# A change to a kernel

A Trainium2 kernel in Tile. Each change is traced through the code before it is run; then its result is given, and at the end why.

## The inputs

From the reference program:

~~~python
kernel_name = 'mk_cond_seq_d2_seqx_r2_9f001e'
~~~

The reference program's inputs, by name, type and shape:

~~~text
x: float32 [8, 512, 512]
cond_1024: float32 [8, 512]
mask_BxSxSx11_ik0: int32 [8, 512, 512, 11]
L0_cond_W_self: float32 [512, 1024]
L0_cond_b_self: float32 [512]
L0_cond_w_bias: float32 [11]
L0_cond_b_bias: float32 []
L0_cond_Wq: float32 [2, 512, 512]
L0_cond_bq: float32 [2, 512]
L0_cond_Wk: float32 [2, 512, 512]
L0_cond_bk: float32 [2, 512]
L0_cond_Wout: float32 [2, 16, 32, 512]
L0_cond_bout: float32 [2, 512]
L1_cond_ln_g: float32 [512]
L1_cond_ln_b: float32 [512]
L1_cond_Wg: float32 [512, 512]
L1_cond_bg: float32 [512]
L1_cond_Wb: float32 [512, 512]
L1_cond_bb: float32 [512]
L1_cond_Wqkv: float32 [1536, 512]
L1_cond_bqkv: float32 [1536]
L1_cond_Wp: float32 [512, 512]
L1_cond_bp: float32 [512]
L1_cond_W1: float32 [2048, 512]
L1_cond_b1: float32 [2048]
L1_cond_W2: float32 [512, 2048]
L1_cond_b2: float32 [512]
~~~

## The kernel

This version passes the check below. Parts that the changes do not touch are left out, as marked.

~~~python
import math
from contextlib import ExitStack
import concourse.bass as bass
import concourse.tile as tile
from concourse import mybir
from concourse.masks import make_identity
from concourse._compat import with_exitstack
F32 = mybir.dt.float32
BF16 = mybir.dt.bfloat16
I32 = mybir.dt.int32
AF = mybir.ActivationFunctionType
ALU = mybir.AluOpType
AX = mybir.AxisListType
PSUM = bass.MemoryType.PSUM
DRAM = bass.MemoryType.DRAM
B, N, F = 8, 512, 512
P = 128
C = N // P
H = 16
DH = F // H
HG = H // 4
NG = 20
D2 = 2 * NG
HM = H * D2
KB = HM // P
L = 11
BH = B // 2
MH = BH * NG
BIG = 9000000000000000.0
EPS = 1e-05
COLS = ["bk0", "bk1", "bq0", "bq1", "bg", "bb", "ln_g", "ln_b", "b_q", "b_k", "b_v"]
ROW_BP, ROW_BOUT, ROW_SELF = 0, 1, 3
@with_exitstack
def graph_then_self_attention(ctx: ExitStack, tc: tile.TileContext, x, cond_t, adj, w_self_t, wq, wk_t,
                              wout_t, wg_t, wb_t, wqkv_t, wp_t, cols, rows, edge, out):
    nc = tc.nc
    def blocks(ap):
        return ap.rearrange("(c p) f -> p c f", p=P)
    const = ctx.enter_context(tc.tile_pool(name="const", bufs=1))
    dram = ctx.enter_context(tc.tile_pool(name="dram", bufs=1, space=DRAM))
    ident = const.tile([P, P], F32, name="ident")
    make_identity(nc, ident)
    vec = const.tile([P, len(COLS), C], F32, name="vec")
    col = {name: vec[:, i, :] for i, name in enumerate(COLS)}
    edge_bc = const.tile([P, L + 1], F32, name="edge_bc")
    minus_half = const.tile([P, C], F32, name="minus_half")
    nc.vector.memset(minus_half, -0.5)
    gates_t = const.tile([P, 2, C, B], F32, name="gates_t")
    gates = dram.tile([B, 2, F], F32, name="gates")
    mid = dram.tile([B, N, F], F32, name="mid")
    c_d = dram.tile([B, 6, F], BF16, name="c_d")
    q_d = dram.tile([B, 3, HM], BF16, name="q_d")
    vo_d = dram.tile([B, 2, NG, F], F32, name="vo_d")
    with ExitStack() as l0:
        w0 = l0.enter_context(tc.tile_pool(name="w0", bufs=1))
        xp = l0.enter_context(tc.tile_pool(name="xp", bufs=3))
        two = l0.enter_context(tc.tile_pool(name="two", bufs=2))
        three = l0.enter_context(tc.tile_pool(name="three", bufs=3))
        pro = l0.enter_context(tc.tile_pool(name="pro", bufs=1))
        wring = l0.enter_context(tc.tile_pool(name="wring", bufs=4))
        ps = l0.enter_context(tc.tile_pool(name="ps0", bufs=4, space=PSUM))
        ps_p = l0.enter_context(tc.tile_pool(name="ps_p", bufs=2, space=PSUM))
        l0.enter_context(tc.manual_schedule())
        def bank(name):
            return ps.tile([P, 512], F32, tag="bank", name=name)
        def pair(name):
            return ps_p.tile([P, 2, 512], F32, tag="pair", name=name)
        def weight(name, src):
# ... lines 69 to 95 stand in the diff
            at = c * P + i * (P // 2)
            for b in range(BH):
                (nc.gpsimd if half == 0 else nc.sync).dma_start(a1[NG * b:NG * (b + 1)], adj[BH * half + b, 0:NG, at:at + P // 2, :])
# ... lines 99 to 132 stand in the diff
            for i in range(2):
                nc.tensor.transpose(pt[:, i * P:i * P + MH], both[:, i, :], ident[:MH, :MH])
            for i, dst in enumerate((mask1, add1)):
                nc.scalar.copy(dst[:, BH * half:BH * (half + 1), c, :],
                               pt[:, i * P:i * P + MH].rearrange("p (b m) -> p b m", b=BH))
        def three_terms(src, terms, rest):
            left = src
            for i in range(3):
                nc.vector.tensor_copy(terms[:, i], left)
# ... lines 142 to 158 stand in the diff
            nc.vector.tensor_reduce(sums[:parts], src, AX.X, ALU.add)
            lt = two.tile([P, n, 6], F32, tag=f"lt{n}", name=f"lt_{name}")
            nc.gpsimd.memset(lt, 1.0)
            nc.vector.tensor_scalar(lt[:parts, :, 0:3], sums[:parts].to_broadcast([parts, n, 3]), 0.0, None, ALU.not_equal)
            LT[name] = lt
        def live_rows(parts, n, dst, name):
            lt = LT[name]
            pl = bank(f"pl_{name}")
# ... lines 167 to 180 stand in the diff
                VT[b] = two.tile([P, C, N], F32, tag="vt", bufs=1, name=f"vt_{b}")
            pv = bank(f"pv_{b}_{f}")
# ... lines 183 to 230 stand in the diff
                for g in (2 * g2, 2 * g2 + 1):
# ... lines 232 to 297 stand in the diff
                r, end = h * D2, (h + 1) * D2
                while r < end:
                    i = r // P
                    to = min(end, (i + 1) * P)
                    at = DH * h - 96 * i
                    nc.sync.dma_start(vo[r - i * P:to - i * P, b % 2, i, at:at + DH],
# ... lines 304 to 316 stand in the diff
            m0, s0 = (t[:, 2 * i:2 * i + 2].rearrange("p c m -> p (c m)") for t in A0[b])
            edges(A0[b, i].rearrange("p c (m l) -> p (c m) l", l=L), P, 2 * NG, m0, s0, "e0")
        def outgoing(b):
            m0, s0 = A0[b]
            MASK[b] = two.tile([P, C, 2, NG], F32, tag="mask", name=f"mask_{b}")
            ADD[b] = two.tile([P, C, 2, NG], F32, tag="add", name=f"add_{b}")
            for d, (m, s) in enumerate(((m0, s0), (mask1[:, b], add1[:, b]))):
                nc.gpsimd.tensor_copy(MASK[b][:, :, d, :], m)
                far = two.tile([P, C, NG], F32, tag="far", bufs=1, name=f"far_{b}_{d}")
                nc.gpsimd.tensor_scalar(far, m, 1.0, BIG, ALU.subtract, ALU.mult)
                nc.gpsimd.tensor_tensor(ADD[b][:, :, d, :], s, far, ALU.add)
        T, WT = {}, {}
        def scores0(b, c):
            cut = slice(c * P, (c + 1) * P)
            pss = pair(f"pss_{b}_{c}")
            for i in range(2):
                on = slice(i * HM // 2, (i + 1) * HM // 2)
                o = pss[:, i, :HM // 2]
                for k in range(C):
                    nc.tensor.matmul(o, SF[b][:, k, cut], KQ[b][:, k, on], start=(k == 0), stop=False)
                nc.tensor.matmul(o, ones_b, QR[b][:, on], start=False, stop=True)
            t = three.tile([P, H, D2], F32, tag="t", name=f"t_{b}_{c}")
            nh = H // 2
            for i in range(2):
                nc.vector.tensor_tensor(t[:, i * nh:(i + 1) * nh], pss[:, i, :HM // 2].rearrange("p (h e) -> p h e", h=nh),
                                        MASK[b][:, c, None].rearrange("p o d m -> p o (d m)").to_broadcast([P, nh, D2]), ALU.mult)
            nc.gpsimd.tensor_tensor(t, t, ADD[b][:, c, None].rearrange("p o d m -> p o (d m)").to_broadcast([P, H, D2]), ALU.add)
            T[b, c] = t
        def exps0(b, c):
            t = T[b, c]
            tv = t.rearrange("p h (d m) -> p (h d) m", d=2)
            top = three.tile([P, 2 * H, 1], F32, tag="top", name=f"top_{b}_{c}")
            nc.vector.tensor_reduce(top, tv, AX.X, ALU.max)
            nc.gpsimd.tensor_tensor(tv, tv, top.to_broadcast([P, 2 * H, NG]), ALU.subtract)
            nc.scalar.activation(tv, tv, AF.Exp)
        def normalize0(b, c):
            tv = T[b, c].rearrange("p h (d m) -> p (h d) m", d=2)
            den = three.tile([P, 2 * H, 1], F32, tag="den", name=f"den_{b}_{c}")
            nc.vector.tensor_reduce(den, tv, AX.X, ALU.add)
            nc.vector.reciprocal(den, den)
            nc.gpsimd.tensor_tensor(tv, tv, den.to_broadcast([P, 2 * H, NG]), ALU.mult)
        def turn_weights(b, c):
            flat = T[b, c].rearrange("p h e -> p (h e)")
            pt = pair(f"ptw_{b}_{c}").rearrange("p a n -> p (a n)")
            for i in range(KB):
                nc.tensor.transpose(pt[:, i * P:(i + 1) * P], flat[:, i * P:(i + 1) * P], ident)
            wt = two.tile([P, KB, P], F32, tag="wt", name=f"wt_{b}_{c}")
            nc.scalar.copy(wt, pt[:, :KB * P].rearrange("p (i n) -> p i n", i=KB))
            WT[b, c] = wt
        def result0(b, c):
            cut = slice(c * P, (c + 1) * P)
            po = bank(f"po_{b}_{c}")
            for g in range(HG):
                nc.tensor.matmul(po[:, g * P:(g + 1) * P], SF[b][:, g, cut], ident, is_transpose=True, start=(g == 0), stop=False)
            for i in range(KB):
                nc.tensor.matmul(po[:, 96 * i:96 * i + P], WT[b, c][:, i, :], vo[:, b % 2, i, :], start=False, stop=(i == KB - 1))
            nc.vector.scalar_tensor_tensor(X[b][:, c, :], po, 0.0, X[b][:, c, :], ALU.max, ALU.add)
            nc.scalar.dma_start(mid[b, c * P:(c + 1) * P, :], X[b][:, c, :])
        def gate_vectors():
            pg = bank("pg")
            for i, (src, name) in enumerate(((wg_t, "wg"), (wb_t, "wb"))):
                w = weight(name, src)
                for f in range(C):
                    at = (i * C + f) * B
                    for k in range(C):
                        nc.tensor.matmul(pg[:, at:at + B], w[:, k, f * P:(f + 1) * P], cond_sb[:, k, :],
                                         start=(k == 0), stop=(k == C - 1))
            gb = pro.tile([P, 2, C, B], F32, name="gb")
            for i, name in enumerate(("bg", "bb")):
                nc.vector.tensor_tensor(gb[:, i], pg[:, i * C * B:(i + 1) * C * B].rearrange("p (c b) -> p c b", b=B),
                                        col[name].unsqueeze(2).to_broadcast([P, C, B]), ALU.add)
            for i, name in enumerate(("ln_g", "ln_b")):
                nc.vector.tensor_tensor(gates_t[:, i], gb[:, 0], col[name].unsqueeze(2).to_broadcast([P, C, B]), ALU.mult)
            nc.vector.tensor_tensor(gates_t[:, 1], gates_t[:, 1], gb[:, 1], ALU.add)
            for i in range(2):
                pr = bank(f"pr_{i}")
                for f in range(C):
                    nc.tensor.transpose(pr[:B, f * P:(f + 1) * P], gates_t[:, i, f, :], ident)
# ... lines 395 to 428 stand in the diff
                normalize0(*slots[n + 1])
# ... lines 430 to 437 stand in the diff
                    exps0(*slots[n + 2])
            if c == 2 and b + 2 < B:
                live_of(b + 2)
# ... lines 441 to 446 stand in the diff
                if b + 1 < B:
                    outgoing(b + 1)
# ... lines 449 to 469 stand in the diff
    zp = ctx.enter_context(tc.tile_pool(name="zp", bufs=1, reuse_waits="tile"))
    hp = ctx.enter_context(tc.tile_pool(name="hp", bufs=2, reuse_waits="tile"))
    qkp = ctx.enter_context(tc.tile_pool(name="qkp", bufs=1, reuse_waits="tile"))
    vp = ctx.enter_context(tc.tile_pool(name="vp", bufs=2, reuse_waits="tile"))
    aop = ctx.enter_context(tc.tile_pool(name="aop", bufs=6, reuse_waits="tile"))
    gp = ctx.enter_context(tc.tile_pool(name="gp", bufs=1, reuse_waits="tile"))
    op = ctx.enter_context(tc.tile_pool(name="op", bufs=2, reuse_waits="tile"))
    ep = ctx.enter_context(tc.tile_pool(name="ep", bufs=8, reuse_waits="tile"))
    tp = ctx.enter_context(tc.tile_pool(name="tp", bufs=8, reuse_waits="tile"))
    small = ctx.enter_context(tc.tile_pool(name="small", bufs=4, reuse_waits="tile"))
    ps_s = ctx.enter_context(tc.tile_pool(name="ps_s1", bufs=2, space=PSUM))
    ps_g = ctx.enter_context(tc.tile_pool(name="ps_g1", bufs=3, space=PSUM))
    ps_a = ctx.enter_context(tc.tile_pool(name="ps_a1", bufs=1, space=PSUM))
    def bank(name):
        return ps_g.tile([P, 512], F32, tag="bank", name=name)
    wqkv = [w1.tile([P, C, F], F32, tag=f"wqkv{i}", name=f"wqkv{i}") for i in range(3)]
    for i in range(3):
        nc.sync.dma_start(wqkv[i], blocks(wqkv_t[i]))
    wp = w1.tile([P, C, F], F32, name="wp")
    nc.sync.dma_start(wp, blocks(wp_t))
    bp_bc = w1.tile([P, F], F32, name="bp_bc")
    nc.sync.dma_start(bp_bc, rows[ROW_BP].partition_broadcast(P))
    X, Z, HT, Q, K, V, AO, GATE, STATS = {}, {}, {}, {}, {}, {}, {}, {}, {}
    def statistics(src, name):
        st = small.tile([P, 6], F32, tag="st", name=f"st_{name}")
        nc.vector.bn_stats(st, src)
        mv = small.tile([P, 2], F32, tag="mv", name=f"mv_{name}")
        nc.vector.bn_aggr(mv, st)
        nc.vector.tensor_scalar(mv[:, 1:2], mv[:, 1:2], EPS, None, ALU.add)
        nc.gpsimd.tensor_tensor(mv[:, 1:2], mv[:, 1:2], minus_half[:, 0:1], ALU.pow)
        STATS[name] = mv
    def value_bias():
        bv = zp.tile([P, C, P], F32, tag="z", name="bv")
        nc.vector.tensor_scalar(bv, col["b_v"].unsqueeze(2).to_broadcast([P, C, P]), att_scale, None, ALU.mult)
        pb = bank("pbv")
        for k in range(C):
            nc.tensor.matmul(pb, bv[:, k, :], wp[:, k, :], start=(k == 0), stop=(k == C - 1))
        nc.vector.tensor_tensor(bp_bc, pb, bp_bc, ALU.add)
    def fetch(b):
        X[b] = xq.tile([P, C, F], F32, tag="xq", name=f"xq_{b}")
        nc.sync.dma_start(X[b], blocks(mid[b]))
    def norm_stats(b, c):
        statistics(X[b][:, c, :], f"{b}_{c}")
    def norm(b, c):
        if c == 0:
            Z[b] = zp.tile([P, C, F], F32, tag="z", name=f"z_{b}")
        mv = STATS[f"{b}_{c}"]
        nc.vector.tensor_scalar(Z[b][:, c, :], X[b][:, c, :], mv[:, 0:1], mv[:, 1:2], ALU.subtract, ALU.mult)
        nc.gpsimd.tensor_tensor(X[b][:, c, :], X[b][:, c, :], bp_bc, ALU.add)
    def turn(b, f):
        if f == 0:
            HT[b] = hp.tile([P, C, N], F32, tag="ht", name=f"ht_{b}")
        pz = bank(f"pz_{b}_{f}")
        for c in range(C):
            nc.tensor.transpose(pz[:, c * P:(c + 1) * P], Z[b][:, c, f * P:(f + 1) * P], ident)
        nc.scalar.activation(HT[b][:, f, :], pz, AF.Identity, bias=gates_t[:, 1, f, b:b + 1], scale=gates_t[:, 0, f, b:b + 1])
    class Group:
        def __init__(self, name, stationary, moving, after):
            self.name, self.stationary, self.moving, self.after = name, stationary, moving, after
        def half(self, n):
            if n == 0:
                self.out = bank(self.name)
# ... lines 532 to 535 left out
    def q_or_k(b, i, f):
        def after(out):
            dst = qkp.tile([P, N], F32, tag=f"{'qk'[i]}{(HG * b + f) % 5}", name=f"{'qk'[i]}_{b}_{f}")
# ... lines 539 to 565 left out
    def scores(n):
        b, g, c = steps[n]
        S[n] = [ps_s.tile([P, 2, N], F32, tag="s", name=f"s_{n}_{pair}") for pair in range(2)]
        for j in range(4):
            on = slice(DH * j, DH * (j + 1))
            nc.tensor.matmul(S[n][j // 2][:, j % 2, :], Q[b, g][on, c * P:(c + 1) * P], K[b, g][on, :], start=True, stop=True)
    def tops(n):
        TOP[n] = small.tile([P, 4], F32, tag="top", name=f"top_{n}")
        DEN[n] = small.tile([P, 4], F32, tag="den", name=f"den_{n}")
        for pair in range(2):
            nc.vector.tensor_reduce(TOP[n][:, 2 * pair:2 * pair + 2], S[n][pair], AX.X, ALU.max, negate=True)
    def exps(n):
        E[n] = []
        for j in range(4):
            e = ep.tile([P, N], F32, tag="e", name=f"e_{n}_{j}")
            nc.scalar.activation(e, S[n][j // 2][:, j % 2, :], AF.Exp, bias=TOP[n][:, j:j + 1], accum_out=DEN[n][:, j:j + 1])
            E[n].append(e)
    def normalize(n, pair):
        at = slice(2 * pair, 2 * pair + 2)
        nc.vector.reciprocal(DEN[n][:, at], DEN[n][:, at])
        for j in (2 * pair, 2 * pair + 1):
            nc.gpsimd.tensor_scalar(E[n][j], E[n][j], DEN[n][:, j:j + 1], att_scale, ALU.mult, ALU.mult)
    def turn_probs(n, j):
        pt = bank(f"pt1_{n}_{j}")
        for k in range(C):
            nc.tensor.transpose(pt[:, k * P:(k + 1) * P], E[n][j][:, k * P:(k + 1) * P], ident)
        et = ET[n, j] = tp.tile([P, C, P], F32, tag="et", name=f"et_{n}_{j}")
        (nc.scalar.copy if j < 2 else nc.vector.tensor_copy)(et, pt.rearrange("p (k n) -> p k n", k=C))
    def weigh(n):
        b, g, c = steps[n]
        if c == 0:
            PAO[b, g] = ps_a.tile([P, 512], F32, tag="pao", name=f"pao_{b}_{g}")
        for k in range(C):
            for j in range(4):
                h = 4 * g + j
                nc.tensor.matmul(PAO[b, g][DH * j:DH * (j + 1), c * P:(c + 1) * P], V[b][:, k, DH * h:DH * (h + 1)],
                                 ET[n, j][:, k, :], start=(k == 0), stop=(k == C - 1))
        if c == C - 1:
            AO[b, g] = aop.tile([P, N], F32, tag="ao", name=f"ao_{b}_{g}")
            nc.scalar.copy(AO[b, g], PAO[b, g])
    def group_of(b, at):
        own = {0: (0, 1), 1: (1, 1), 3: (0, 2), 5: (1, 2), 7: (0, 3), 9: (1, 3)}
        if at in own:
            return q_or_k(b, *own[at])
        if at < 9:
            return project(b - 1, at // 2 - 1) if b > 0 else None
        if b + 1 == B:
            return None
        return q_or_k(b + 1, at - 10, 0) if at < 12 else value(b + 1, at - 12)
    with tc.manual_schedule():
        for b in range(3):
            fetch(b)
        value_bias()
        for c in range(C):
            norm_stats(0, c)
        for c in range(C):
            norm(0, c)
        for f in range(C):
            turn(0, f)
        for group in [q_or_k(0, 0, 0), q_or_k(0, 1, 0)] + [value(0, c) for c in range(C)]:
            group.half(0)
            group.half(1)
        scores(0)
        tops(0)
        exps(0)
        for pair in range(2):
            normalize(0, pair)
        for n, (b, g, c) in enumerate(steps):
# ... lines 634 to 646 stand in the diff
                group.half(0)
            if more:
                normalize(n + 1, 0)
            for j in (2, 3):
                turn_probs(n, j)
            if more:
                normalize(n + 1, 1)
            if b > 0 and at in (3, 5, 7, 9):
                finish(b - 1, (at - 3) // 2)
            if group:
                group.half(1)
            if b == 0 and at < 5 or 11 <= at < 16 and b + 2 < B:
                ahead, i = (1, at) if at < 5 else (b + 2, at - 11)
                if i > 0:
                    norm(ahead, i - 1)
                if i < C:
                    norm_stats(ahead, i)
            if 6 <= at < 10 and b + 1 < B:
                turn(b + 1, at - 6)
            if at == 9 and b > 0 and b + 2 < B:
                fetch(b + 2)
        weigh(len(steps) - 1)
        for c in range(C):
            group = project(B - 1, c)
            group.half(0)
            group.half(1)
        for c in range(C):
            finish(B - 1, c)
def kernel(**inputs):
    import numpy as np
    import concourse.bacc as bacc
    from concourse.bass_utils import run_bass_kernel_spmd
# ... lines 679 to 681 left out
    bqkv = a["L1_cond_bqkv"].reshape(F, 3)
# ... lines 683 to 687 left out
    for d in range(2):
        vectors[f"bk{d}"] = a["L0_cond_bk"][d]
        vectors[f"bq{d}"] = a["L0_cond_bq"][d]
    arrays = {
        "x": a["x"],
        "cond_t": a["cond_1024"].T,
        "adj": a["mask_BxSxSx11_ik0"],
        "w_self_t": a["L0_cond_W_self"].T,
        "wq": a["L0_cond_Wq"],
        "wk_t": a["L0_cond_Wk"].transpose(0, 2, 1),
        "wout_t": a["L0_cond_Wout"].reshape(2, F, F).transpose(0, 2, 1),
        "wg_t": a["L1_cond_Wg"].T,
        "wb_t": a["L1_cond_Wb"].T,
        "wqkv_t": a["L1_cond_Wqkv"].reshape(F, 3, F).transpose(1, 2, 0),
        "wp_t": a["L1_cond_Wp"].T,
        "cols": np.concatenate([columns(vectors[name]) for name in COLS], axis=1),
        "rows": np.concatenate([a["L1_cond_bp"][None], a["L0_cond_bout"], a["L0_cond_b_self"][None]], axis=0),
        "edge": np.concatenate([a["L0_cond_w_bias"], a["L0_cond_b_bias"].reshape(1)]),
# ... lines 706 to 712 left out
    args.append(nc.dram_tensor("out", (B, N, F), F32, kind="ExternalOutput").ap())
# ... lines 714 to 717 left out
~~~

## The check

Each version is built for the chip and then run in the instruction-level simulator with its race detector on. The run must end, and the outputs must be finite and agree with the reference within bounds. A version can fail by a data race, a semaphore race, a deadlock, NaN or inf, wrong values, a read of memory that it has not written, or a refusal by the build. The simulator fills memory that was never written with NaN and refuses most reads of bytes that still belong to an earlier tile. Tile gives a tile its slot at its first write; tiles of one tag take their slots in the order in which the code first writes them, while other ready work may be reordered; a deadlock over slots is found when the kernel is built. The race detector takes semaphore waits and drains, with what follows from them, as order. Queue order serves between TensorE's matmuls and transposes, except in the row-tile case below; on another engine it does not order a compute instruction's write after an earlier compute instruction's read, whatever the distance. It also counts as data races, when nothing orders them, two engines on one PSUM bank and 32-partition quadrant, reads included; two matmuls from different row tiles of one tiling mode into one bank and quadrant; and two Pool instructions in which different Q7 cores both read or both write the same 16 partitions, the cores being counted from each operand's start partition. A wait on an engine's compute instruction covers its earlier compute instructions. Most reads of SBUF or PSUM bytes last written under another tensor's name are refused, padding included.

## Change 1, to the kernel above

~~~diff
--- before.py
+++ after.py
@@ -69,27 +69,28 @@
             t = wring.tile([P, C, F], F32, tag="w", name=name)
             nc.sync.dma_start(t, blocks(src))
             return t
-        cond_sb = pro.tile([P, C, B], F32, name="cond_sb")
-        nc.sync.dma_start(cond_sb, blocks(cond_t))
         x_kv = wring.tile([MH, 2, F], F32, tag="w", name="x_kv")
-        for i in range(2):
+        for i, queue in enumerate((nc.scalar, nc.sync)):
             for b in range(BH):
-                nc.sync.dma_start(x_kv[NG * b:NG * (b + 1), i, :], x[BH * i + b, 0:NG, :])
-        wc = weight("wc", w_self_t[F:2 * F, :])
+                queue.dma_start(x_kv[NG * b:NG * (b + 1), i, :], x[BH * i + b, 0:NG, :])
         ws = w0.tile([P, C, F], F32, name="ws")
         nc.sync.dma_start(ws, blocks(w_self_t[0:F, :]))
-        nc.sync.dma_start(vec, cols.rearrange("p (k c) -> p k c", c=C))
-        nc.sync.dma_start(edge_bc, edge.partition_broadcast(P))
-        def room(name):
-            return w0.tile([P, 3 * C * HM], F32, tag="kq3", name=name)
-        early = room("early")
+        cond_sb = pro.tile([P, C, B], F32, name="cond_sb")
+        nc.scalar.dma_start(cond_sb, blocks(cond_t))
+        wc = wring.tile([P, C, F], F32, tag="w", name="wc")
+        nc.scalar.dma_start(wc, blocks(w_self_t[F:2 * F, :]))
+        early = two.tile([P, C * N], F32, tag="sf", name="early")
         cw = early[:B + 1, 0:F]
-        nc.sync.dma_start(cw[B:B + 1, :], rows[ROW_SELF:ROW_SELF + 1, :])
+        nc.scalar.dma_start(cw[B:B + 1, :], rows[ROW_SELF:ROW_SELF + 1, :])
         X = {}
         def load_x(b):
             X[b] = xp.tile([P, C, F], F32, tag="x", name=f"x_{b}")
             nc.sync.dma_start(X[b], blocks(x[b]))
         load_x(0)
+        nc.sync.dma_start(vec, cols.rearrange("p (k c) -> p k c", c=C))
+        nc.sync.dma_start(edge_bc, edge.partition_broadcast(P))
+        def room(name):
+            return w0.tile([P, 3 * C * HM], F32, tag="kq3", name=name)
         A1, WK = {}, {}
         def load_a1(half, c, i):
             a1 = pro.tile([MH, P // 2, L], I32, tag="a1", bufs=4, name=f"a1_{half}_{c}_{i}")
@@ -99,34 +100,37 @@
             A1[half, c, i] = a1
         for d in range(2):
             WK[d] = weight(f"wk{d}", wk_t[d])
-        for n in range(C):
-            load_a1(0, n // 2, n % 2)
-        ones = const.tile([1, P], F32, name="ones")
-        nc.vector.memset(ones, 1.0)
-        ones_b = const.tile([3, P], BF16, name="ones_b")
-        nc.vector.memset(ones_b, 1.0)
+        ones_b = const.tile([P, P], BF16, name="ones_b")
+        nc.vector.memset(ones_b, 0.0)
+        nc.vector.memset(ones_b[0:3, :], 1.0)
+        Q_ROW, C_ROW, LIVES = ([w0.tile([P, n], BF16, tag=f"{name}_{i}", name=f"{name}_{i}") for i in range(2)]
+                               for name, n in (("q_row", HM), ("c_row", F), ("live", N)))
+        for t in Q_ROW + C_ROW + LIVES:
+            nc.gpsimd.memset(t, 0.0)
         head = pro.tile([P, 4], F32, name="head")
         nc.vector.memset(head, 0.0)
         for j in range(4):
             nc.vector.memset(head[DH * j:DH * (j + 1), j:j + 1], 1.0)
         def edges(src, parts, n, mask, bias, tag):
-            total = pro.tile([P, n], F32, tag=f"{tag}_total", name=f"{tag}_total") if tag == "e1" else \
-                two.tile([P, n], F32, tag=f"{tag}_total", bufs=1, name=f"{tag}_total")
+            total = pro.tile([P, n], F32, tag=f"{tag}_total", bufs=2, name=f"{tag}_total")
+            weighted = src.bitcast(F32)
             nc.vector.tensor_reduce(total[:parts], src, AX.X, ALU.add)
             nc.vector.tensor_scalar(mask, total[:parts], 0.0, None, ALU.is_gt)
-            prod = pro.tile([P, n, L], F32, tag=f"{tag}_prod", name=f"{tag}_prod") if tag == "e1" else \
-                two.tile([P, n, L], F32, tag=f"{tag}_prod", bufs=1, name=f"{tag}_prod")
-            nc.vector.tensor_tensor(prod[:parts], src, edge_bc[:parts, None, 0:L].to_broadcast([parts, n, L]), ALU.mult)
-            nc.vector.tensor_reduce(total[:parts], prod[:parts], AX.X, ALU.add)
+            nc.vector.tensor_tensor(weighted, src, edge_bc[:parts, None, 0:L].to_broadcast([parts, n, L]), ALU.mult)
+            nc.vector.tensor_reduce(total[:parts], weighted, AX.X, ALU.add)
             nc.vector.tensor_scalar(bias, total[:parts], edge_bc[:parts, L:L + 1], None, ALU.add)
+        vo = w0.tile([P, 2, KB, P], F32, name="vo")
+        nc.gpsimd.memset(vo, 0.0)
+        for n in range(C):
+            load_a1(0, n // 2, n % 2)
         mask1 = w0.tile([P, B, C, NG], F32, name="mask1")
         add1 = w0.tile([P, B, C, NG], F32, name="add1")
         BOTH = {}
-        def incoming_edges(half, c):
-            both = BOTH[half, c] = pro.tile([MH, 2, P], F32, tag="both", bufs=2, name=f"both_{half}_{c}")
-            for i in range(2):
-                at = slice(i * P // 2, (i + 1) * P // 2)
-                edges(A1[half, c, i], MH, P // 2, both[:, 0, at], both[:, 1, at], "e1")
+        def incoming_edges(half, c, i):
+            if i == 0:
+                BOTH[half, c] = pro.tile([MH, 2, P], F32, tag="both", bufs=2, name=f"both_{half}_{c}")
+            both, at = BOTH[half, c], slice(i * P // 2, (i + 1) * P // 2)
+            edges(A1[half, c, i], MH, P // 2, both[:, 0, at], both[:, 1, at], "e1")
         def incoming(half, c):
             both = BOTH[half, c]
             pt = bank(f"pt_{half}_{c}")
@@ -142,17 +146,6 @@
                 if i < 2:
                     nc.vector.tensor_tensor(rest, left, terms[:, i], ALU.subtract)
                     left = rest
-        pcw = bank("pcw")
-        for k in range(C):
-            nc.tensor.matmul(pcw[:B, :], cond_sb[:, k, :], wc[:, k, :], start=(k == 0), stop=(k == C - 1))
-        nc.scalar.copy(cw[:B, :], pcw[:B, :])
-        c_terms = early[:B + 1, 2 * F:2 * F + 3 * F // 2].bitcast(BF16).rearrange("p (i n) -> p i n", i=3)
-        three_terms(cw, c_terms, early[:B + 1, F:2 * F])
-        nc.scalar.dma_start(c_d[:, 0:3, :], c_terms[0:B])
-        nc.scalar.dma_start(c_d[:, 3:6, :].rearrange("b i n -> b (i n)").unsqueeze(0),
-                            c_terms[B:B + 1].rearrange("p i n -> p (i n)").unsqueeze(1).to_broadcast([1, B, 3 * F]))
-        c_all = two.tile([P, C * N], F32, tag="sf", name="c_all")[:6].bitcast(BF16).rearrange("p (b n) -> p b n", n=F)[:, :B]
-        nc.scalar.dma_start(c_all, c_d.rearrange("b i n -> i b n"))
         LT = {}
         def live_sums(src, parts, n, name):
             sums = two.tile([P, n, 1], F32, tag=f"sums{n}", name=f"sums_{name}")
@@ -167,14 +160,6 @@
             for c in range(n):
                 nc.tensor.transpose(pl[:6, c * parts:(c + 1) * parts], lt[:parts, c, :], ident[:parts, :parts])
             nc.scalar.copy(dst, pl[:6, :n * parts])
-        vtk = three.tile([P, C, 2 * MH], F32, tag="t", name="vtk")
-        for i in range(2):
-            pv = bank(f"pvk_{i}")
-            for f in range(C):
-                nc.tensor.transpose(pv[:, f * MH:(f + 1) * MH], x_kv[:, i, f * P:(f + 1) * P], ident[:MH, :MH])
-            (nc.scalar.copy if i else nc.vector.tensor_copy)(
-                vtk[:, :, i * MH:(i + 1) * MH], pv[:, :C * MH].rearrange("p (f m) -> p f m", f=C))
-        live_kv = pro.tile([6, 2 * MH], BF16, name="live_kv")
         VT, LIVE, SF, CR, QR = {}, {}, {}, {}, {}
         def turn_x(b, f):
             if f == 0:
@@ -183,48 +168,107 @@
             for c in range(C):
                 nc.tensor.transpose(pv[:, c * P:(c + 1) * P], X[b][:, c, f * P:(f + 1) * P], ident)
             nc.scalar.copy(VT[b][:, f, :], pv)
+        def c_row(b):
+            CR[b], LIVE[b] = C_ROW[b % 2], LIVES[b % 2]
+            nc.sync.dma_start(CR[b][0:6, :], c_d[b])
         def live_of(b):
-            CR[b] = two.tile([6, F], BF16, tag="c_row", name=f"c_row_{b}")
-            nc.sync.dma_start(CR[b], c_d[b])
-            LIVE[b] = two.tile([6, N], BF16, tag="live", name=f"live_{b}")
-            live_rows(P, C, LIVE[b], f"{b}")
-        def self_feat(b, f):
-            if f == 0:
+            c_row(b)
+            live_rows(P, C, LIVE[b][0:6, :], f"{b}")
+        def self_feat(b, blocks_of_f):
+            if 0 in blocks_of_f:
                 SF[b] = two.tile([P, C, N], F32, tag="sf", name=f"sf_{b}")
-            psf = bank(f"psf_{b}_{f}")
-            cut = slice(f * P, (f + 1) * P)
-            for k in range(C):
-                nc.tensor.matmul(psf, ws[:, k, cut], VT[b][:, k, :], start=(k == 0), stop=False)
-            nc.tensor.matmul(psf, CR[b][:, cut], LIVE[b], start=False, stop=True)
-            (nc.scalar.copy if f % 2 else nc.vector.tensor_copy)(SF[b][:, f, :], psf)
-        live_sums(x_kv, MH, 2, "kv")
-        live_sums(X[0], P, C, "0")
-        WO = {d: weight(f"wo{d}", wout_t[d]) for d in range(2)}
+            psf = {f: bank(f"psf_{b}_{f}") for f in blocks_of_f}
+            for f in blocks_of_f:
+                for k in range(C):
+                    nc.tensor.matmul(psf[f], ws[:, k, f * P:(f + 1) * P], VT[b][:, k, :], start=(k == 0), stop=False)
+            for f in blocks_of_f:
+                nc.tensor.matmul(psf[f], CR[b][:, f * P:(f + 1) * P], LIVE[b], start=False, stop=True)
+                (nc.scalar.copy if f % 2 or b == 0 else nc.vector.tensor_copy)(SF[b][:, f, :], psf[f])
+        A0 = {}
+        def q_row(b):
+            QR[b] = Q_ROW[b % 2]
+            nc.sync.dma_start(QR[b][0:3, :], q_d[b])
+        def load_a0(b):
+            for i in range(2):
+                A0[b, i] = two.tile([P, 2, NG * L], I32, tag="a0", name=f"a0_{b}_{i}")
+                nc.sync.dma_start(A0[b, i], adj[b, i * N // 2:(i + 1) * N // 2, 0:NG, :].rearrange("(c p) m l -> p c (m l)", p=P))
+        vtk = three.tile([P, C, 2 * MH], F32, tag="t", name="vtk")
+        for i in range(2):
+            pv = bank(f"pvk_{i}")
+            for f in range(C):
+                nc.tensor.transpose(pv[:, f * MH:(f + 1) * MH], x_kv[:, i, f * P:(f + 1) * P], ident[:MH, :MH])
+            (nc.scalar.copy if i else nc.vector.tensor_copy)(
+                vtk[:, :, i * MH:(i + 1) * MH], pv[:, :C * MH].rearrange("p (f m) -> p f m", f=C))
+        sums_kv = pro.tile([MH, 2], F32, name="sums_kv")
+        nc.vector.tensor_reduce(sums_kv, x_kv, AX.X, ALU.add)
+        own = pro.tile([MH, BH], F32, name="own")
+        nc.vector.tensor_reduce(own, ident[:MH, :MH].rearrange("p (b m) -> p b m", b=BH), AX.X, ALU.add)
+        nc.vector.tensor_scalar(sums_kv, sums_kv, 0.0, None, ALU.not_equal)
+        lt_kv = pro.tile([MH, 2, B + 1], F32, name="lt_kv")
+        nc.vector.memset(lt_kv, 0.0)
+        nc.vector.memset(lt_kv[:, :, B:B + 1], 1.0)
+        for i in range(2):
+            nc.vector.tensor_scalar(lt_kv[:, i, BH * i:BH * (i + 1)], own, sums_kv[:, i:i + 1], None, ALU.mult)
         sfk = pro.tile([P, C, 2 * MH], F32, name="sfk")
         psk = [pair(f"psk_{i}") for i in range(2)]
         for f in range(C):
             o = psk[f // 2][:, f % 2, :2 * MH]
-            cut = slice(f * P, (f + 1) * P)
             for k in range(C):
-                nc.tensor.matmul(o, ws[:, k, cut], vtk[:, k, :], start=(k == 0), stop=False)
+                nc.tensor.matmul(o, ws[:, k, f * P:(f + 1) * P], vtk[:, k, :], start=(k == 0), stop=False)
+        live_kv = pro.tile([B + 1, 2 * MH], BF16, name="live_kv")
+        pl = bank("pl_kv")
+        for i in range(2):
+            nc.tensor.transpose(pl[:B + 1, i * MH:(i + 1) * MH], lt_kv[:, i, :], ident[:MH, :MH])
+        nc.scalar.copy(live_kv, pl[:B + 1, :2 * MH])
+        pcw = bank("pcw")
+        for k in range(C):
+            nc.tensor.matmul(pcw[:B, :], cond_sb[:, k, :], wc[:, k, :], start=(k == 0), stop=(k == C - 1))
+        nc.scalar.copy(cw[:B, :], pcw[:B, :])
+        c_terms = early[:B + 1, 2 * F:2 * F + 3 * F // 2].bitcast(BF16).rearrange("p (i n) -> p i n", i=3)
+        three_terms(cw, c_terms, early[:B + 1, F:2 * F])
+        nc.sync.dma_start(c_d[:, 0:3, :], c_terms[0:B])
+        nc.sync.dma_start(c_d[:, 3:6, :].rearrange("b i n -> b (i n)").unsqueeze(0),
+                          c_terms[B:B + 1].rearrange("p i n -> p (i n)").unsqueeze(1).to_broadcast([1, B, 3 * F]))
+        c_row(0)
+        prep = room("prep")
+        WO = [prep[:, d * C * F:(d + 1) * C * F].rearrange("p (c f) -> p c f", c=C) for d in range(2)]
+        for d in range(2):
+            nc.sync.dma_start(WO[d], blocks(wout_t[d]))
+        bout = prep[:MH, 2 * C * F:2 * C * F + 2 * F].rearrange("p (d f) -> p d f", d=2)
+        nc.sync.dma_start(bout, rows[ROW_BOUT:ROW_BOUT + 2, :].partition_broadcast(MH))
+        WQ = {(d, 0): weight(f"wq{d}_0", wq[d]) for d in range(2)}
+        load_a0(0)
+        for b in (1, 2):
+            load_x(b)
+        live_sums(X[0], P, C, "0")
         for f in range(C):
             turn_x(0, f)
-        live_rows(MH, 2, live_kv, "kv")
-        live_of(0)
-        incoming_edges(0, 0)
         for f in range(C):
-            for b in range(B):
-                at = slice(b * NG, (b + 1) * NG)
-                nc.tensor.matmul(psk[f // 2][:, f % 2, at], c_all[:, b, f * P:(f + 1) * P], live_kv[:, at],
-                                 start=False, stop=(b == B - 1))
+            for i in range(3):
+                nc.tensor.matmul(psk[f // 2][:, f % 2, :2 * MH], c_terms[:, i, f * P:(f + 1) * P], live_kv,
+                                 start=False, stop=(i == 2))
             if f % 2:
                 nc.scalar.copy(sfk[:, f - 1:f + 1, :], psk[f // 2][:, :, :2 * MH])
+        live_rows(P, C, LIVES[0][0:6, :], "0")
+        for n in range(C):
+            incoming_edges(0, n // 2, n % 2)
+        for n in range(C, 2 * C):
+            load_a1(0, n // 2, n % 2)
+        for f in (0, 2):
+            self_feat(0, (f, f + 1))
+        for c in (0, 1):
+            incoming(0, c)
         kt = pro.tile([P, 2, HG, 2 * MH], F32, name="kt")
-        later = room("later")
-        bout = later[:1, 4 * HM * 2:4 * HM * 2 + 2 * F].rearrange("p (d n) -> p d n", d=2)
-        nc.sync.dma_start(bout, rows[ROW_BOUT:ROW_BOUT + 2, :].unsqueeze(0))
+        made = two.tile([P, C, HM], F32, tag="kq1", name="made").rearrange("p c m -> p (c m)")
         nk = B * HG * D2
-        kqb = later[:4, 0:nk]
+        kqb = made[:4, 0:nk]
+        scale = 1.0 / math.sqrt(DH)
+        bks = pro.tile([P, 2, HG], F32, name="bks")
+        bqh = pro.tile([P, 2, HG, 4], F32, name="bqh")
+        for d in range(2):
+            nc.vector.tensor_scalar(bks[:, d, :], col[f"bk{d}"], scale, None, ALU.mult)
+            for g in range(HG):
+                nc.vector.tensor_scalar(bqh[:, d, g, :], head, col[f"bq{d}"][:, g:g + 1], None, ALU.mult)
         for d in range(2):
             for g2 in range(2):
                 pk = pair(f"pk_{d}_{g2}")
@@ -232,66 +276,56 @@
                     o = pk[:, g % 2, :2 * MH]
                     for k in range(C):
                         nc.tensor.matmul(o, WK[d][:, k, g * P:(g + 1) * P], sfk[:, k, :], start=(k == 0), stop=(k == C - 1))
-                    nc.vector.tensor_scalar(kt[:, d, g, :], o, col[f"bk{d}"][:, g:g + 1], 1.0 / math.sqrt(DH), ALU.add, ALU.mult)
-        WQ = {(d, 0): weight(f"wq{d}_0", wq[d]) for d in range(2)}
-        for b in (1, 2):
-            load_x(b)
+                    nc.scalar.activation(kt[:, d, g, :], o, AF.Identity, bias=bks[:, d, g:g + 1], scale=scale)
         for d in range(2):
-            bqh = pro.tile([P, HG, 4], F32, tag="bqh", bufs=2, name=f"bqh_{d}")
-            for g in range(HG):
-                nc.vector.tensor_scalar(bqh[:, g, :], head, col[f"bq{d}"][:, g:g + 1], None, ALU.mult)
             pb = pair(f"pb_{d}")
             for g in range(HG):
-                nc.tensor.matmul(pb[:4, g // 2, (g % 2) * 2 * MH:(g % 2 + 1) * 2 * MH], bqh[:, g, :], kt[:, d, g, :],
+                nc.tensor.matmul(pb[:4, g // 2, (g % 2) * 2 * MH:(g % 2 + 1) * 2 * MH], bqh[:, d, g, :], kt[:, d, g, :],
                                  start=True, stop=True)
-            self_feat(0, 2 * d)
             for g in range(HG):
                 nc.scalar.copy(kqb.rearrange("p (b g e) -> p b g e", b=B, g=HG)[:, :, g, d * NG:(d + 1) * NG],
                                pb[:4, g // 2, (g % 2) * 2 * MH:(g % 2 + 1) * 2 * MH].rearrange("p (b m) -> p b m", b=B))
-        q_terms = later[:4, 2 * nk:2 * nk + 3 * nk // 2].bitcast(BF16).rearrange("p (i n) -> p i n", i=3)
-        three_terms(kqb, q_terms, later[:4, nk:2 * nk])
-        for f in (1, 3):
-            self_feat(0, f)
+        terms = two.tile([P, C, HM], F32, tag="kq1", name="q_terms").rearrange("p c m -> p (c m)")
+        q_terms = terms[:4, 0:3 * nk // 2].bitcast(BF16).rearrange("p (i n) -> p i n", i=3)
+        three_terms(kqb, q_terms, made[:4, nk:2 * nk])
         for i in range(3):
             for j in range(4):
-                nc.scalar.dma_start(q_d[:, i].rearrange("b (g j e) -> b g j e", g=HG, j=4)[:, :, j, :].unsqueeze(0),
+                nc.sync.dma_start(q_d[:, i].rearrange("b (g j e) -> b g j e", g=HG, j=4)[:, :, j, :].unsqueeze(0),
                                   q_terms[j:j + 1, i, :].rearrange("p (b g e) -> p b g e", b=B, g=HG))
+        for b in range(2):
+            q_row(b)
         KQ = {}
-        def keys(half):
-            wq_sb = [WQ[d, half] for d in range(2)]
-            most = room(f"kq3_{half}").rearrange("p (b f e) -> p b f e", b=3, f=C)
-            last = two.tile([P, C, HM], F32, tag="kq1", name=f"kq1_{half}")
-            for i in range(3):
-                KQ[BH * half + i] = most[:, i]
-            KQ[BH * half + 3] = last
-            n = 0
-            for f in range(C):
-                for d in range(2):
-                    pq = [pair(f"pq_{half}_{f}_{d}_{i}") for i in range(2)]
-                    for g in range(HG):
-                        for j in range(4):
-                            on = slice(DH * j, DH * (j + 1))
-                            nc.tensor.matmul(pq[j // 2][:, j % 2, g * MH:(g + 1) * MH], wq_sb[d][on, g, f * P:(f + 1) * P],
-                                             kt[on, d, g, half * MH:(half + 1) * MH], start=True, stop=True)
-                    for j in range(4):
-                        src = pq[j // 2][:, j % 2, :HG * MH].rearrange("p (g b m) -> p g b m", g=HG, b=BH)
-                        n += 1
-                        copy = nc.scalar.copy if n % 2 else nc.vector.tensor_copy
-                        copy(most[:, :, f, :].rearrange("p b (g j e) -> p g j b e", g=HG, j=4)[:, :, j, :, d * NG:(d + 1) * NG],
-                             src[:, :, 0:3, :])
-                        copy(last[:, f, :].rearrange("p (g j e) -> p g j e", g=HG, j=4)[:, :, j, d * NG:(d + 1) * NG],
-                             src[:, :, 3, :])
-        vo = w0.tile([P, 2, KB, P], F32, name="vo")
-        nc.gpsimd.memset(vo, 0.0)
+        def keys(half, f, d):
+            if f == 0 and d == 0:
+                most = room(f"kq3_{half}").rearrange("p (b f e) -> p b f e", b=3, f=C)
+                last = two.tile([P, C, HM], F32, tag="kq1", name=f"kq1_{half}")
+                for i in range(3):
+                    KQ[BH * half + i] = most[:, i]
+                KQ[BH * half + 3] = last
+                KQ[half, "most"] = most
+            most, last = KQ[half, "most"], KQ[BH * half + 3]
+            name = f"pq_{half}_{f}_{d}"
+            pq = [bank(f"{name}_{j}") for j in range(4)] if d else [t[:, j] for t in (pair(name), pair(f"{name}_")) for j in range(2)]
+            for g in range(HG):
+                for j in range(4):
+                    on = slice(DH * j, DH * (j + 1))
+                    nc.tensor.matmul(pq[j][:, g * MH:(g + 1) * MH], WQ[d, half][on, g, f * P:(f + 1) * P],
+                                     kt[on, d, g, half * MH:(half + 1) * MH], start=True, stop=True)
+            for j in range(4):
+                src = pq[j][:, :HG * MH].rearrange("p (g b m) -> p g b m", g=HG, b=BH)
+                copy = nc.scalar.copy if j % 2 else nc.vector.tensor_copy
+                copy(most[:, :, f, :].rearrange("p b (g j e) -> p g j b e", g=HG, j=4)[:, :, j, :, d * NG:(d + 1) * NG],
+                     src[:, :, 0:3, :])
+                copy(last[:, f, :].rearrange("p (g j e) -> p g j e", g=HG, j=4)[:, :, j, d * NG:(d + 1) * NG],
+                     src[:, :, 3, :])
         def out_weights(d, half):
             pw = bank(f"pw_{d}_{half}")
             for k in range(C):
-                nc.tensor.matmul(pw[:MH, :], sfk[:, k, half * MH:(half + 1) * MH], WO[d][:, k, :], start=(k == 0), stop=False)
-            nc.tensor.matmul(pw[:MH, :], ones[:, :MH], bout[:, d, :], start=False, stop=True)
+                nc.tensor.matmul(pw[:MH, :], sfk[:, k, half * MH:(half + 1) * MH], WO[d][:, k, :], start=(k == 0), stop=(k == C - 1))
             vot = pro.tile([MH, F], F32, tag="vot", bufs=2, name=f"vot_{d}_{half}")
-            nc.scalar.copy(vot, pw[:MH, :])
+            nc.vector.tensor_tensor(vot, pw[:MH, :], bout[:, d, :], ALU.add)
             for b in range(BH):
-                nc.scalar.dma_start(vo_d[BH * half + b, d], vot[NG * b:NG * (b + 1), :])
+                nc.gpsimd.dma_start(vo_d[BH * half + b, d], vot[NG * b:NG * (b + 1), :])
         def load_vo(b):
             src = vo_d[b].rearrange("d m f -> (d m) f")
             for h in range(H):
@@ -304,13 +338,6 @@
                                       src[r - h * D2:to - h * D2, DH * h:DH * (h + 1)])
                     r = to
         MASK, ADD = {}, {}
-        A0 = {}
-        def load_a0(b):
-            QR[b] = two.tile([3, HM], BF16, tag="q_row", name=f"q_row_{b}")
-            nc.sync.dma_start(QR[b], q_d[b])
-            for i in range(2):
-                A0[b, i] = two.tile([P, 2, NG * L], I32, tag="a0", name=f"a0_{b}_{i}")
-                nc.sync.dma_start(A0[b, i], adj[b, i * N // 2:(i + 1) * N // 2, 0:NG, :].rearrange("(c p) m l -> p c (m l)", p=P))
         def outgoing_edges(b, i):
             if i == 0:
                 A0[b] = [two.tile([P, C, NG], F32, tag=f"a0_{k}", bufs=1, name=f"a0_{k}_{b}") for k in range(2)]
@@ -395,34 +422,30 @@
                 gate_rows = pro.tile([B, F], F32, tag="vot", bufs=2, name=f"gate_rows_{i}")
                 nc.scalar.copy(gate_rows, pr[:B, :])
                 nc.sync.dma_start(gates[:, i, :], gate_rows)
+        for n in range(C, 2 * C):
+            incoming_edges(0, n // 2, n % 2)
         for d in range(2):
             for half in range(2):
                 out_weights(d, half)
-        incoming_edges(0, 1)
-        for n in range(C, 2 * C):
-            load_a1(0, n // 2, n % 2)
-        keys(0)
-        for f in range(C):
-            turn_x(1, f)
-        for c in (0, 1):
-            incoming(0, c)
-        for c in (2, 3):
-            incoming_edges(0, c)
-        live_sums(X[1], P, C, "1")
         for c in (2, 3):
             incoming(0, c)
-        load_vo(0)
-        load_a0(0)
         for i in range(2):
             outgoing_edges(0, i)
         outgoing(0)
+        for f in range(C):
+            for d in range(2):
+                keys(0, f, d)
+        load_vo(0)
         load_a0(1)
-        live_of(1)
+        live_sums(X[1], P, C, "1")
         slots = [(b, c) for b in range(B) for c in range(C)]
         for slot in slots[:2]:
             scores0(*slot)
             exps0(*slot)
         normalize0(*slots[0])
+        for f in range(C):
+            turn_x(1, f)
+        live_of(1)
         for n, (b, c) in enumerate(slots):
             turn_weights(b, c)
             if n + 1 < len(slots):
@@ -430,8 +453,8 @@
             if n + 2 < len(slots):
                 scores0(*slots[n + 2])
             for i in range(2):
-                if c < 2 and b + 1 < B:
-                    self_feat(b + 1, 2 * c + i)
+                if i == 0 and c < 2 and b + 1 < B:
+                    self_feat(b + 1, (2 * c, 2 * c + 1))
                 if c >= 2 and b + 2 < B:
                     turn_x(b + 2, 2 * (c - 2) + i)
                 if i == 0 and n + 2 < len(slots):
@@ -441,6 +464,8 @@
             result0(b, c)
             if c < 2 and b + 1 < B:
                 outgoing_edges(b + 1, c)
+            for i in {(0, 2): (0,), (0, 3): (1,), (1, 2): (2,), (1, 3): (3,), (2, 2): (4, 5), (2, 3): (6, 7)}.get((b, c), ()):
+                incoming_edges(1, i // 2, i % 2)
             if c == 0 and b + 2 < B:
                 live_sums(X[b + 2], P, C, f"{b + 2}")
             if c == 1:
@@ -449,21 +474,22 @@
                     load_vo(b + 1)
                 if b + 2 < B:
                     load_a0(b + 2)
+            if c == 2 and b + 2 < B:
+                q_row(b + 2)
             if c == C - 1 and b + 3 < B:
                 load_x(b + 3)
-            if b < 2:
-                if c % 2 == 0:
-                    for i in range(2):
-                        load_a1(1, 2 * b + c // 2, i)
-                else:
-                    incoming_edges(1, 2 * b + c // 2)
-            if 1 <= b <= 2 and c % 2 == 0:
-                incoming(1, 2 * (b - 1) + c // 2)
+            if (b, c) in ((0, 0), (1, 3)):
+                for n in range(C):
+                    load_a1(1, 2 * b + n // 2, n % 2)
+            if (b, c) in ((1, 0), (2, 0), (3, 0)):
+                for half_c in {1: (0,), 2: (1,), 3: (2, 3)}[b]:
+                    incoming(1, half_c)
             if b == 2 and c == 0:
                 gate_vectors()
                 WQ.update({(d, 1): weight(f"wq{d}_1", wq[d]) for d in range(2)})
-            if b == 3 and c == 1:
-                keys(1)
+            if n in (10, 11, 12, 13):
+                for d in range(2):
+                    keys(1, n - 10, d)
     att_scale = 1.0 / math.sqrt(F)
     w1 = ctx.enter_context(tc.tile_pool(name="w1", bufs=1, reuse_waits="tile"))
     xq = ctx.enter_context(tc.tile_pool(name="xq", bufs=3, reuse_waits="tile"))
@@ -634,13 +660,13 @@
             at = n % 16
             group = group_of(b, at)
             more = n + 1 < len(steps)
+            if n > 0:
+                weigh(n - 1)
             if more:
                 scores(n + 1)
                 tops(n + 1)
             for j in (0, 1):
                 turn_probs(n, j)
-            if n > 0:
-                weigh(n - 1)
             if more:
                 exps(n + 1)
             if group:
~~~

### Trace

1. The hunks, in order.
   - Loads: `x_kv` splits over the scalar and sync queues. `cond_sb`, `wc` and the self row move to scalar. `early` goes from tag `kq3` to tag `sf`.
   - `ones` is dropped. `ones_b`, `Q_ROW`, `C_ROW` and `LIVES` become 128-row tiles with zero rows. `edges` works in place through `src.bitcast(F32)`. The `vo` memset moves up.
   - `pcw`/`c_all` are removed. `live_kv` becomes 9 rows, and `c_terms` feeds `psk` directly.
   - `WO` and `bout` move into `prep` (tag `kq3`). `made` and `q_terms` use tag `kq1`.
   - `keys` is split per (f, d), with d=1 on four `bank` tiles. `out_weights` adds the bias on VectorE and stores through gpsimd.
   - The slot loop has a new schedule for a1, incoming, `q_row` and `keys(1, ...)`. In the second layer `weigh(n - 1)` moves ahead of `scores(n + 1)`.

2. Ring `w`, four slots. First writes: x_kv s0, wc s1, wk0 s2, wk1 s3, wq0_0 s0, wq1_0 s1, wg s2, wb s3, wq0_1 s0, wq1_1 s1. wq0_0 needs x_kv read out; the `pvk` transposes and the `sums_kv` reduce precede it. wq1_0 needs wc, whose reader `pcw` precedes it. wg and wb follow `pk`. wq0_1 loads at n=8, after all of `keys(0, ...)`. No tile waits on a later reader.

3. Ring `sf`, two slots: early s0, sf_0 s1, sf_1 s0. `early` uses columns up to 2F+3F/2 = 1792 of 2048. Its last readers are the `c_d` stores and the `psk` matmuls, both before the loop; sf_1 is first written at n=0. Rows 0-7 of `cw` come from `pcw` and row 8 from the DMA, so `three_terms` over 9 rows reads written bytes.

4. Is the new live term the same sum? `own[p,b]` sums the 20-wide blocks of the 80x80 identity, giving 1 where row p belongs to batch b. `lt_kv[:, i, 4i:4i+4]` is `own` times the nonzero flag, and column 8 is 1. Transposed, `live_kv` is [9,160]. Against `c_terms[:, i, ...]` for i = 0,1,2 it gives flag*cw[b] + b_self, as the old six-row form did. The `psk` groups start at k=0, each f in its own bank, and stop at i=2. No other `pair` tile is taken meanwhile.

5. 128-row operands: can NaN enter by unwritten rows? `for t in Q_ROW + C_ROW + LIVES: nc.gpsimd.memset(t, 0.0)` covers all rows; `ones_b` is zeroed and then rows 0:3 are set. `q_row`, `c_row` and `live_rows` rewrite only rows 0:3 or 0:6. The rest multiply zero by zero.

6. Are these persistent tiles overwritten early? `q_row(b + 2)` runs at c=2, where `scores0(n+2)` is already at (b+1,0), so `QR[b]` had its last read at c=1. `live_of(b + 2)` at c=2 rewrites the rows of `self_feat(b)`, finished an iteration before. Tile orders the DMA after those reads.

7. In-place `edges`: the int32 reduce reads `src`, the mask is taken from `total`, then `tensor_tensor(weighted, src, ...)` writes each 4-byte element onto itself. fp32 `tensor_tensor` has no two-port mode by the Trainium skill's VectorE page, so the half-split overlap hazard does not arise. Each `A1` and `A0[b, i]` tile is consumed once, so no later trip sees weighted floats as ints.

8. a1 ring of four. Half 0 loads c 0-1, consumes, loads c 2-3, consumes before the loop. At (0,0) half 1 loads c 0-1; these are consumed at (0,2), (0,3), (1,2), (1,3). At (1,3) the consume line precedes the load of c 2-3, consumed at (2,2) and (2,3). `both`, two slots: both_1_0 is read at (1,0), both_1_1 at (2,0), so both_1_2 at (2,2) and both_1_3 at (2,3) find free slots; they are read at (3,0). `outgoing(4)` at (3,1) then finds `mask1` complete.

9. `for n in range(C)` clobbers the enumerate variable. It happens at n=0 and n=7, leaving 3; the later `if n in (10, 11, 12, 13)` is false for 0, 7 and 3 alike. `enumerate` resets it.

10. `kq3`: prep holds 4096+1024 = 5120 of 7680 columns. Its last reader `out_weights` precedes `keys(0,0,0)`. kq3_1 is first written at n=10; the last read of kq3_0 is `scores0(2,3)`, slot 11, issued at n=9. `kq1`: made s0, q_terms s1, kq1_0 s0, kq1_1 s1. nk=1280, so made uses 2560 of 2560 and q_terms 1920. KQ[3] in kq1_0 is read to n=13 and not replaced. Keys end at n=13; `scores0(4,0)` comes at n=14.

11. Row tiles in `keys`: j selects rows 32j and `pq[j]` a separate bank, both for two pairs and for four banks. Different row tiles never meet in one bank, and slot reuse follows the copies. d=1 needs all four `bank` slots; earlier holders are released by copies already issued, so PE cannot wait on itself. Each bank has one copying engine per j.

12. `out_weights`: the VectorE add has PSUM `pw[:80]` and SBUF `bout`, one PSUM input, both at partition 0, and `bout` is broadcast to 80 rows. The bias activation gives scale*o + scale*bk, equal to the old form. The gpsimd store is a DMA from SBUF, legal.

13. Space: the row tiles keep their bytes, early's room is shared, and about 4.5 KiB of `prod` goes against a few hundred bytes of small tiles. No growth.

14. `weigh(n - 1)` earlier: ET[n-1] was copied in the previous trip. PAO's next tile follows the copy to AO. AO k is written at step 4k+4, still ahead of that step's `group.half`; at=12 reuses batch b-1's g=0, whose last projection ran at at=8. PAO, `s` and `bank` are separate banks, so the new PE neighbours do not share one.

15. Nothing found fails. The riskiest new access is the kq3_1 write at n=10 over kq3_0, closed by `scores0(*slots[n + 2])` having issued slot 11 at n=9. What remains is the builder's treatment of `bitcast` on an a1 tile and of a two-row `partition_broadcast`, which no printed line contradicts. The forecast is a pass.

Verdict before the run: it passes the check (chance of passing: 84 in 100).

### Result

The version passed the check.

## Why change 1 passed

A near version produced NaN or inf:

~~~text
NonfiniteError: q_d_73 has 1920 nan elements, 100%
~~~

From that version to this one:

~~~diff
--- before.py
+++ after.py
@@ -186,7 +186,8 @@
                 (nc.scalar.copy if f % 2 or b == 0 else nc.vector.tensor_copy)(SF[b][:, f, :], psf[f])
         A0 = {}
-        def load_a0(b):
+        def q_row(b):
             QR[b] = Q_ROW[b % 2]
             nc.sync.dma_start(QR[b][0:3, :], q_d[b])
+        def load_a0(b):
             for i in range(2):
                 A0[b, i] = two.tile([P, 2, NG * L], I32, tag="a0", name=f"a0_{b}_{i}")
@@ -292,4 +293,6 @@
                 nc.sync.dma_start(q_d[:, i].rearrange("b (g j e) -> b g j e", g=HG, j=4)[:, :, j, :].unsqueeze(0),
                                   q_terms[j:j + 1, i, :].rearrange("p (b g e) -> p b g e", b=B, g=HG))
+        for b in range(2):
+            q_row(b)
         KQ = {}
         def keys(half, f, d):
@@ -472,4 +475,6 @@
                 if b + 2 < B:
                     load_a0(b + 2)
+            if c == 2 and b + 2 < B:
+                q_row(b + 2)
             if c == C - 1 and b + 3 < B:
                 load_x(b + 3)
~~~

The easiest break is the first read of the DRAM tile `q_d`. The change calls `load_a0(0)` right after the `wq` weights, long before `kt`, `kqb` and `q_terms` exist. In the kernel before the change the read of `q_d[b]` stood inside `load_a0`, which was harmless: `load_a0(0)` came after the `q_d` stores.

This version splits the read into `q_row`. The loop `for b in range(2): q_row(b)` follows the twelve stores (three terms times four `j`), which together write all of `q_d`. Tile tracks read-after-write in traced order, so each load waits for them. `q_row(b + 2)` comes later still.

The near version kept `nc.sync.dma_start(QR[b][0:3, :], q_d[b])` inside `load_a0`. Its early call therefore read DRAM that nothing had written, and a store traced later gives that read nothing to wait for. The message fits: `q_d` with 1920 NaN elements, 100%, is 3 x 640, one batch's `[3, HM]`, very likely batch 0. The call `load_a1(0, ...)` and the other early loads read kernel inputs, so they carry no such risk; the exception, `c_row(0)`, reads `c_d` and is traced after the two stores that fill it.

The deciding rule comes from the check (unwritten memory holds NaN) and Tile's traced dependencies.

On a chip. No chip run of this version is shown, and a pass in the simulator leaves that open.

The trace in hindsight. The forecast was right, but no step decided the place where the near version broke. Step 6 follows `q_row(b + 2)` only for early overwriting of `QR[b]`; it does not ask who has written `q_d` before `q_row(0)`, though `load_a0(0)` had moved ahead of the stores. Step 15 names the kq3_1 write as riskiest; that count holds: slot 11 is issued at n=9.

Step 1 is wrong that `pcw` is removed: its matmuls and the copy into `cw` move below the first `psk` matmuls, and only `c_all` goes; step 3 itself takes rows 0-7 of `cw` from `pcw`. Recounted: 1792 of 2048, 5120 of 7680, nk=1280, and 2816 + 1760 = 4576 bytes of `prod`.

The pass settles, for the simulator, step 15's doubt about `bitcast` and the two-row `partition_broadcast`. Step 11's "copies already issued" was asserted without listing the earlier holders.

To carry over. When a load helper is called earlier for prefetch, list every read in its body and check for each DRAM scratch tile that the stores filling it are traced before the new call.
